# Softmax-denominator inversion in the attention phase: the vector engine's full-width step is divided into quarters over later slots

A Trainium2 kernel in raw Bass, reviewed for correctness before it was run.

## The reference

~~~python
import numpy as np
import jax
import jax.numpy as jnp
def _softmax(x, axis=-1):
    return jax.nn.softmax(x, axis=axis)
def _gelu(x):
    return jax.nn.gelu(x, approximate=True)
def _silu(x):
    return jax.nn.silu(x)
def _sigmoid(x):
    return jax.nn.sigmoid(x)
def _layernorm(x, axis=-1, eps=1e-05):
    m = jnp.mean(x, axis=axis, keepdims=True)
    v = jnp.var(x, axis=axis, keepdims=True)
    return (x - m) / jnp.sqrt(v + eps)
def _scatter_add(tgt, idx, src, axis=0):
    return tgt.at[idx].add(src)
def _segment_sum(src, seg, n):
    return jax.ops.segment_sum(src, seg, n)
kernel_name = 'mk_seq_preln_d1_jaxref_r4_e8a406'
def setup_inputs(seed: int=0):
    np.random.seed(seed)
    _w = jnp.asarray
    def _L0_attn_setup():
        import jax, jax.numpy as jnp
        import numpy as np
        EPS = 1e-10
        def scores_dtype(x):
            return x.dtype
        key = jax.random.key(seed)
        ks = jax.random.split(key, 5)
        B, S, D, N, H = (2, 512, 256, 16, 64)
        init_range = 0.02
        residual = jax.random.normal(ks[0], (B, S, D), dtype=jnp.float32)
        W_key = jax.random.normal(ks[1], (N, D, H), dtype=jnp.float32) * init_range
        W_query = jax.random.normal(ks[2], (N, D, H), dtype=jnp.float32) * init_range
        W_values = jax.random.normal(ks[3], (N, D, H), dtype=jnp.float32) * init_range
        W_output = jax.random.normal(ks[4], (N, H, D), dtype=jnp.float32) * init_range
        return {'residual': residual, 'W_key': W_key, 'W_query': W_query, 'W_values': W_values, 'W_output': W_output, 'Bias_key': jnp.zeros((N, H), jnp.float32), 'Bias_query': jnp.zeros((N, H), jnp.float32), 'Bias_values': jnp.zeros((N, H), jnp.float32), 'Bias_output': jnp.zeros((D,), jnp.float32)}
    _L0_attn_in = _L0_attn_setup()
    def _L0_ffn_setup():
        import jax, jax.numpy as jnp
        import numpy as np
        GROUP = 16
        EPS = 1e-05
        def _dequant(q, scale):
            w = q.astype(jnp.float32) / 7.5 - 1.0
            return w * jnp.repeat(scale, GROUP, axis=1)
        def _qlora_linear(x, q, scale, bias, la, lb):
            w = _dequant(q, scale)
            base = jnp.einsum('btd,od->bto', x, w) + bias
            lora = jnp.einsum('btr,or->bto', jnp.einsum('btd,rd->btr', x, la), lb)
            return base + lora
        def _layernorm(x, g, b):
            mu = jnp.mean(x, axis=-1, keepdims=True)
            var = jnp.mean(jnp.square(x - mu), axis=-1, keepdims=True)
            return (x - mu) * jax.lax.rsqrt(var + EPS) * g + b
        key = jax.random.key(seed)
        ks = jax.random.split(key, 6)
        D, R, B, T = (256, 32, 8, 1024)
        x = jax.random.normal(ks[0], (B, T, D), dtype=jnp.float32)
        qweights = jax.random.randint(ks[1], (6, D, D), 0, 16, dtype=jnp.int32)
        scales = jax.random.uniform(ks[2], (6, D, D // GROUP), dtype=jnp.float32)
        biases = jax.random.normal(ks[3], (6, D), dtype=jnp.float32) * 0.02
        lora_a = jax.random.normal(ks[4], (6, R, D), dtype=jnp.float32) * 0.02
        lora_b = jax.random.normal(ks[5], (6, D, R), dtype=jnp.float32) * 0.02
        ln_gamma = jnp.ones((3, D), dtype=jnp.float32)
        ln_beta = jnp.zeros((3, D), dtype=jnp.float32)
        return {'x': x, 'qweights': qweights, 'scales': scales, 'biases': biases, 'lora_a': lora_a, 'lora_b': lora_b, 'ln_gamma': ln_gamma, 'ln_beta': ln_beta}
    _L0_ffn_in = _L0_ffn_setup()
    _d = {'L0_attn_residual': _L0_attn_in['residual'], 'L0_attn_W_key': _L0_attn_in['W_key'], 'L0_attn_W_query': _L0_attn_in['W_query'], 'L0_attn_W_values': _L0_attn_in['W_values'], 'L0_attn_W_output': _L0_attn_in['W_output'], 'L0_attn_Bias_key': _L0_attn_in['Bias_key'], 'L0_attn_Bias_query': _L0_attn_in['Bias_query'], 'L0_attn_Bias_values': _L0_attn_in['Bias_values'], 'L0_attn_Bias_output': _L0_attn_in['Bias_output'], 'L0_ffn_qweights': _L0_ffn_in['qweights'], 'L0_ffn_scales': _L0_ffn_in['scales'], 'L0_ffn_biases': _L0_ffn_in['biases'], 'L0_ffn_lora_a': _L0_ffn_in['lora_a'], 'L0_ffn_lora_b': _L0_ffn_in['lora_b'], 'L0_ffn_ln_gamma': _L0_ffn_in['ln_gamma'], 'L0_ffn_ln_beta': _L0_ffn_in['ln_beta']}
    _x0 = _d['L0_attn_residual']
    _d['L0_attn_residual'] = jax.random.normal(jax.random.fold_in(jax.random.key(seed), 1), (2, 2048, 256), dtype=_x0.dtype)
    del _x0
    return _d
def reference(L0_attn_residual, L0_attn_W_key, L0_attn_W_query, L0_attn_W_values, L0_attn_W_output, L0_attn_Bias_key, L0_attn_Bias_query, L0_attn_Bias_values, L0_attn_Bias_output, L0_ffn_qweights, L0_ffn_scales, L0_ffn_biases, L0_ffn_lora_a, L0_ffn_lora_b, L0_ffn_ln_gamma, L0_ffn_ln_beta):
    def _L0_attn_ref(residual, W_key, W_query, W_values, W_output, Bias_key, Bias_query, Bias_values, Bias_output):
        import jax, jax.numpy as jnp
        import numpy as np
        EPS = 1e-10
        def scores_dtype(x):
            return x.dtype
        B, S, D = residual.shape
        N, _, H = W_key.shape
        keys = jnp.einsum('bse,neh->bsnh', residual, W_key) + Bias_key
        queries = jnp.einsum('bse,neh->bsnh', residual, W_query) + Bias_query
        values = jnp.einsum('bse,neh->bsnh', residual, W_values) + Bias_values
        scores = jnp.einsum('bknh,bqnh->bnqk', keys, queries) / jnp.sqrt(jnp.asarray(H, scores_dtype(residual)))
        q_idx = jnp.arange(S)[:, None]
        k_idx = jnp.arange(S)[None, :]
        causal_mask = q_idx < k_idx
        scores = jnp.where(causal_mask[None, None, :, :], jnp.asarray(EPS, scores.dtype), scores)
        probs = jax.nn.softmax(scores, axis=3)
        weighted = jnp.einsum('bnqk,bknh->bqnh', probs, values)
        out = jnp.einsum('bqnh,nhe->bqe', weighted, W_output) + Bias_output
        return out
    def _L0_ffn_ref(x, qweights, scales, biases, lora_a, lora_b, ln_gamma, ln_beta):
        import jax, jax.numpy as jnp
        import numpy as np
        GROUP = 16
        EPS = 1e-05
        def _dequant(q, scale):
            w = q.astype(jnp.float32) / 7.5 - 1.0
            return w * jnp.repeat(scale, GROUP, axis=1)
        def _qlora_linear(x, q, scale, bias, la, lb):
            w = _dequant(q, scale)
            base = jnp.einsum('btd,od->bto', x, w) + bias
            lora = jnp.einsum('btr,or->bto', jnp.einsum('btd,rd->btr', x, la), lb)
            return base + lora
        def _layernorm(x, g, b):
            mu = jnp.mean(x, axis=-1, keepdims=True)
            var = jnp.mean(jnp.square(x - mu), axis=-1, keepdims=True)
            return (x - mu) * jax.lax.rsqrt(var + EPS) * g + b
        h = x
        for blk in range(3):
            i0, i1 = (2 * blk, 2 * blk + 1)
            y = _qlora_linear(h, qweights[i0], scales[i0], biases[i0], lora_a[i0], lora_b[i0])
            y = _layernorm(y, ln_gamma[blk], ln_beta[blk])
            y = jax.nn.gelu(y, approximate=False)
            y = _qlora_linear(y, qweights[i1], scales[i1], biases[i1], lora_a[i1], lora_b[i1])
            h = y + h
        return h
    x = L0_attn_residual
    x = x + _L0_attn_ref(_layernorm(x, axis=-1), L0_attn_W_key, L0_attn_W_query, L0_attn_W_values, L0_attn_W_output, L0_attn_Bias_key, L0_attn_Bias_query, L0_attn_Bias_values, L0_attn_Bias_output)
    x = x + _L0_ffn_ref(_layernorm(x, axis=-1), L0_ffn_qweights, L0_ffn_scales, L0_ffn_biases, L0_ffn_lora_a, L0_ffn_lora_b, L0_ffn_ln_gamma, L0_ffn_ln_beta)
    return x
_drawn_inputs = setup_inputs
def setup_inputs(seed=0):
    import zlib
    import numpy as np
    out = dict(_drawn_inputs(seed))
    spreads = {'L0_attn_Bias_key': (0.0, 2.0),
     'L0_attn_Bias_query': (0.0, 0.8),
     'L0_attn_Bias_values': (0.0, 0.1),
     'L0_attn_Bias_output': (0.0, 0.1),
     'L0_ffn_ln_gamma': (1.0, 0.2),
     'L0_ffn_ln_beta': (0.0, 0.1)}
    factors = {'L0_attn_W_key': 8.0,
     'L0_attn_W_query': 8.0,
     'L0_attn_W_values': 8.0,
     'L0_ffn_biases': 7.861,
     'L0_ffn_lora_a': 4.789,
     'L0_ffn_lora_b': 4.694}
    for name, (base, spread) in spreads.items():
        noise = np.random.default_rng([zlib.crc32(name.encode()), seed]).standard_normal(out[name].shape)
        drawn = base * np.exp(spread * noise) if base else spread * noise
        out[name] = jnp.asarray(drawn.astype(out[name].dtype))
    for name, factor in factors.items():
        out[name] = (out[name] * factor).astype(out[name].dtype)
    return out
~~~

## The kernel before

This version passed the check below.

Parts that the change does not touch are left out, as marked.

~~~python
from contextlib import ExitStack
import numpy as np
import concourse.bass as bass
from concourse import mybir
F32 = mybir.dt.float32
F32R = mybir.dt.float32r
BF16 = mybir.dt.bfloat16
I32 = mybir.dt.int32
ALU = mybir.AluOpType
ACT = mybir.ActivationFunctionType
AX = mybir.AxisListType
P = 128
CH = 512
SCORE_SCALE = 0.125
MASKED_RAW = 8e-10
MASKED = 1e-10
NEVER = -1e30
LN_EPS = 1e-5
START = 1
def start_counts(nc, sems):
    with nc.Block() as block:
        @block.sync
# ... lines 23 to 25 left out
def layernorm_and_weights(nc, x, qweights, scales, lora_a, lora_b, xnt, wt):
    n_layers, _, D = qweights.shape
    R = lora_a.shape[1]
# ... lines 29 to 31 left out
    with ExitStack() as ctx:
        def sb(name, shape, dt=F32):
            return ctx.enter_context(nc.sbuf_tensor(name, shape, dt))
        sems = []
        def sem(name):
            sems.append(ctx.enter_context(nc.semaphore(name)))
# ... lines 38 to 56 left out
        ps_w = ctx.enter_context(nc.psum_tensor("a_ps_w", [P, 2, halves * D], F32))
        ps_b = ctx.enter_context(nc.psum_tensor("a_ps_b", [P, CH], F32))
        ps_x = ctx.enter_context(nc.psum_tensor("a_ps_x", [P, 2, halves, CH], F32))
# ... lines 60 to 79 left out
        with nc.Block() as block:
# ... lines 81 to 143 left out
            def _(pe):
# ... lines 145 to 155 left out
                for l in range(n_layers):
                    if l >= 2:
                        pe.wait_ge(wt_ready, START + l - 1)
                    for s in range(halves):
                        for h in range(halves):
                            at = s * D + h * P
                            pe.matmul(ps_w[:, l % 2, at:at + P], w_deq[:, l, h, s * P:(s + 1) * P], ident[:, :],
                                      start=(s == 0 and h == 0), stop=False, skip_group_check=True)
                    if l + 1 < n_layers:
                        turn_lora_b(l + 1)
                    pe.wait_ge(lbt_ready, START + l + 1)
                    for s in range(halves):
                        mm = pe.matmul(ps_w[:, l % 2, s * D:(s + 1) * D], la_in[:, l, s * P:(s + 1) * P],
                                       lbt[:, l % 2], start=False, stop=True, skip_group_check=True)
                    mm.then_inc(w_summed, 1)
                with pe.Fori(0, n_chunks // 2) as i:
                    for b in range(2):
                        pe.wait_ge(xn_done, START + 2 * i + b + 1)
                        pe.wait_ge(xt_ready, START + 2 * i)
                        for s in range(halves):
                            for t in range(4):
                                mm = pe.transpose(ps_x[:, b, s, t * P:(t + 1) * P],
                                                  xn[:, b, t, s * P:(s + 1) * P], ident[:, :])
                        mm.then_inc(x_turned, 1)
            @block.scalar
            def _(act):
                def take_lora_b(l):
                    act.wait_ge(lb_turned, START + l + 1)
                    if l >= 2:
                        act.wait_ge(w_summed, START + l - 1)
                    nc.scalar.copy(lbt[:, l % 2], ps_b[0:R, 0:D]).then_inc(lbt_ready, 1)
                take_lora_b(0)
                for l in range(n_layers):
                    if l + 1 < n_layers:
                        take_lora_b(l + 1)
                    act.wait_ge(w_summed, START + l + 1)
                    nc.scalar.copy(w_t[:, l], ps_w[:, l % 2]).then_inc(wt_ready, 1)
                with act.Fori(0, n_chunks // 2) as i:
                    for b in range(2):
                        act.wait_ge(x_turned, START + 2 * i + b + 1)
                        act.wait_ge(xt_stored[b], START + 16 * i)
                        nc.scalar.copy(xt[:, b], ps_x[:, b]).then_inc(xt_ready, 1)
def tiles_of(group):
    order = [1, 2, 3, 0] if group == 3 else list(range(group + 1))
    out = []
    for chunk in order:
        for half in range(2):
            tile, at = [], 0
            for r in (2 * half, 2 * half + 1):
                q0 = 128 * r if chunk == group else 0
                w = CH - q0
                if at and at + w > CH:
                    at = CH
                tile.append((4 * chunk + r, q0, w, at))
                at += w
            out.append(tile)
    return out
GROUPS = [3, 2, 1, 0]
TILES = [(g, tile) for g in GROUPS for tile in tiles_of(g)]
NT = len(TILES)
FIRST_TILE = {g: min(t for t in range(NT) if TILES[t][0] == g) for g in GROUPS}
LAST_TILE = {g: max(t for t in range(NT) if TILES[t][0] == g) for g in GROUPS}
SLOTS = 6 * NT
NP_SLOTS = 3
def pool_ops_before(t):
    n = 0
    for k in range(min(t, LAST_TILE[1] + 1)):
        n += 2 if k == FIRST_TILE[TILES[k][0]] else 4
    return n
POOL_OPS = pool_ops_before(NT)
def slot_user_before(t):
    if t >= NP_SLOTS:
        return 0, t - NP_SLOTS
    return 1, max(k for k in range(NT) if k % NP_SLOTS == t % NP_SLOTS)
MAX_UNITS = [(h, qb, u, min(CH, 128 * (qb + 1) - CH * u))
             for c in GROUPS for qb in range(4 * c + 3, 4 * c - 1, -1) for u in range(c + 1) for h in range(2)]
NMAX = len(MAX_UNITS)
NPROJ = 12
PROJ_SLOT = [3 * u for u in range(NPROJ)]
MAX_SLOT = 37
LAST_MAX = {c: max(v for v in range(NMAX) if MAX_UNITS[v][1] // 4 == c) for c in GROUPS}
FIN = [("bc", 3, 30), ("vt", 3, 50), ("den", 3, 62), ("bc", 2, 66), ("mt", 3, 72), ("vt", 2, 86),
       ("mt", 2, 96), ("den", 2, 98), ("bc", 1, 101), ("vt", 1, 110), ("mt", 1, 112), ("den", 1, 116),
       ("bc", 0, 118), ("mt", 0, 119), ("den", 0, SLOTS), ("vt", 0, SLOTS)]
NFIN = len(FIN)
FIN_FIRST = [("mt", 3), ("mt", 2), ("mt", 1), ("mt", 0), ("vt", 3), ("vt", 2), ("vt", 1), ("vt", 0)]
NFIRST = len(FIN_FIRST)
def attention(nc, xnt, w_qkv, b_qkv, ot):
    n_chunks, _, halves, _ = xnt.shape
    n_b = n_chunks // 4
    n_pairs = w_qkv[0].shape[0] // 2
    N = n_b * n_pairs
    S = 4 * CH
    with ExitStack() as ctx:
        def sb(name, shape, dt=F32):
            return ctx.enter_context(nc.sbuf_tensor(name, shape, dt))
        sems = []
        def sem(name):
            sems.append(ctx.enter_context(nc.semaphore(name)))
            return sems[-1]
        ident = sb("ident", [P, P])
        ident_bf = sb("ident_bf", [P, P], BF16)
        never_above = sb("never_above", [P, P], BF16)
        mask_q = sb("mask_q", [P, CH])
        ones64 = sb("ones64", [P, 64])
        ones_row = sb("ones_row", [P, CH], BF16)
        select = sb("select", [P, 2, P], F32R)
        keys_after = sb("keys_after", [P, CH])
        masked_bias = sb("masked_bias", [P, 1])
        w_in = sb("w_in", [P, halves, 3, P])
        bias = sb("bias", [P, 3])
        xs = sb("xs", [P, 2, halves, CH])
        hi = [sb(f"hi_{m}", [P, S], F32R) for m in "qk"]
# ... lines 269 to 289 left out
        num = sb("num", [P, CH])
        den = sb("den", [P, CH])
        o_out = sb("o_out", [P, 2, CH])
        ps_s = ctx.enter_context(nc.psum_tensor("ps_s", [P, 2, 2 * CH], F32))
        ps_bg = ctx.enter_context(nc.psum_tensor("ps_bg", [P, 2, CH], F32))
        ps_o = ctx.enter_context(nc.psum_tensor("ps_o", [P, CH], F32))
        ps_fin = ctx.enter_context(nc.psum_tensor("ps_fin", [P, CH], F32))
# ... lines 297 to 299 left out
        consts = sem("consts")
        counted = sem("counted")
        w_loaded = sem("w_loaded")
        xs_loaded = [sem(f"xs_loaded{b}") for b in range(2)]
# ... lines 304 to 312 left out
        fin_written = sem("fin_written")
        fin_read = sem("fin_read")
        s_ready = sem("s_ready")
        p_ready = sem("p_ready")
# ... lines 317 to 322 left out
        num_ready = sem("num_ready")
        o_ready = sem("o_ready")
        o_stored = [sem(f"o_stored{b}") for b in range(2)]
        def cols(c):
            return slice(CH * c, CH * (c + 1))
        def fin_before(i, k):
            return NFIN * i + NFIRST + k
        def fin_index(kind, c):
            return [e[:2] for e in FIN].index((kind, c))
        start_counts(nc, sems)
        with nc.Block() as block:
            @block.sync
            def _(sp):
# ... lines 336 to 349 left out
                def install(j, c):
                    sp.wait_ge(proj_read, START + NPROJ * (j + 1))
                    for h in range(2):
                        own = slice(64 * h, 64 * h + 64)
                        for dst, rows, src in ((qq[h], slice(0, 64), hi[0]), (qq[h], slice(64, 128), lo[0]),
                                               (qm[h], slice(0, 64), hi[0]), (kk[h], slice(0, 64), hi[1]),
                                               (kk[h], slice(64, 128), hi[1]), (kl[h], slice(0, 64), lo[1])):
                            sp.dma_start(dst[rows, cols(c)].bitcast(F32), src[own, cols(c)].bitcast(F32)
                                         ).then_inc(stack_in[c], 16)
                def install_max(c, written):
                    sp.wait_ge(fin_read, START + written)
                    for h in range(2):
                        for r in range(4):
                            at = CH * c + P * r
                            sp.dma_start(qm[h][64:65, at:at + P].bitcast(F32),
                                         m_row[4 * h + r:4 * h + r + 1, c, :].bitcast(F32)).then_inc(row_in[c], 16)
                load_weights(0)
# ... lines 367 to 372 left out
                for c in range(2):
                    load_x(1, c)
                for k, (kind, c) in enumerate(FIN_FIRST):
                    if kind == "mt":
                        install_max(c, k + 1)
                with sp.Fori(0, N) as i:
# ... lines 379 to 383 left out
                    for c in GROUPS:
                        sp.wait_ge(pv_done, START + NT * i + LAST_TILE[c] + 1)
                        install(i + 1, c)
                        install_max(c, fin_before(i, fin_index("mt", c)) + 1)
                        sp.wait_ge(o_ready, START + 4 * i + (3 - c) + 1)
                        sp.dma_start(ot[i // n_pairs, i % n_pairs, 3 - c], o_out[:, c % 2]).then_inc(o_stored[c % 2], 16)
                for b in range(2):
# ... lines 391 to 397 left out
            def _(pool):
# ... lines 399 to 408 left out
                g.affine_select(out=tri, in_=tri, compare_op=ALU.is_ge, fill=NEVER,
                                base=0, pattern=[[-1, P]], channel_multiplier=1).then_inc(shaped, 1)
                pool.wait_ge(counted, START + 1)
                for h in range(2):
                    col = partial[:, h, 15, 4:5]
                    g.affine_select(out=col, in_=col, compare_op=ALU.not_equal, fill=NEVER,
                                    base=-(P - 1), pattern=[[0, 1]], channel_multiplier=1).then_inc(shaped, 1)
                with pool.Fori(0, N) as i:
                    n = 0
                    for t in range(LAST_TILE[1] + 1):
                        group, tile = TILES[t]
                        pool.wait_ge(p_ready, START + 2 * NT * i + 2 * t + 2)
                        if t == FIRST_TILE[group]:
                            if group == 1:
                                pool.wait_ge(fin_written, START + fin_before(i, fin_index("den", 3)) + 1)
                            else:
                                pool.wait_ge(fin_written, START + fin_before(i, 0))
                            for h in range(2):
                                pr = probs[h][:, t % NP_SLOTS]
                                g.tensor_tensor(acc[h][:, group % 2, :], pr[:, 0:CH], pr[:, CH:2 * CH], ALU.add).then_inc(added, 1)
                            n += 2
                            continue
                        for kb, q0, w, at in tile:
                            for h in range(2):
                                pool.wait_ge(added, START + POOL_OPS * i + n - 1)
                                g.tensor_tensor(acc[h][:, group % 2, q0:q0 + w], acc[h][:, group % 2, q0:q0 + w],
                                                probs[h][:, t % NP_SLOTS, at:at + w], ALU.add).then_inc(added, 1)
                                n += 1
            @block.tensor
            def _(pe):
# ... lines 439 to 461 left out
                def turn_max(j, c, before):
                    pe.wait_ge(max_ready, START + 4 * j + (3 - c) + 1)
                    pe.wait_ge(fin_read, START + before)
                    pe.matmul(ps_fin[0:8, 0:P], neg_max[:, c, :], ident[:, :],
                              start=True, stop=True).then_inc(fin_written, 1)
                def turn_values(c, before):
                    pe.wait_ge(fin_read, START + before)
                    for r in range(4):
                        mm = pe.transpose(ps_fin[:, r * P:(r + 1) * P], vt[:, CH * c + r * P:CH * c + (r + 1) * P],
                                          ident[:, :])
                    mm.then_inc(fin_written, 1)
                def spread_max(group, before):
                    pe.wait_ge(fin_read, START + before)
                    for h in range(2):
                        mm = pe.matmul(ps_fin[:, :], select[:, h, :], qm[h][:, cols(group)],
                                       start=(h == 0), stop=(h == 1))
                    mm.then_inc(fin_written, 1)
                def denominators(i, group, before):
                    pe.wait_ge(fin_read, START + before)
                    if group:
                        pe.wait_ge(added, START + POOL_OPS * i + pool_ops_before(LAST_TILE[group] + 1))
# ... lines 483 to 485 left out
                    else:
                        for t in range(FIRST_TILE[0], NT):
                            for kb, q0, w, at in TILES[t][1]:
                                for h in range(2):
                                    mm = pe.matmul(ps_fin[64 * h:64 * h + 64, q0:q0 + w], ones64[:, :],
                                                   probs[h][:, t % NP_SLOTS, at:at + w],
                                                   start=(kb == 0), stop=(kb == 3), skip_group_check=True)
                    mm.then_inc(fin_written, 1)
                def scores_wait(i, t, h):
                    group, tile = TILES[t]
                    if h == 0 and t == FIRST_TILE[group]:
                        pe.wait_ge(row_in[group], START + 128 * (i + 1))
                    if h == 0 and t == 0:
                        for c in (3, 2, 1):
                            pe.wait_ge(stack_in[c], START + 192 * (i + 1))
                    if h == 0 and t == LAST_TILE[3] - 1:
                        pe.wait_ge(stack_in[0], START + 192 * (i + 1))
                def scores(t, h, n):
                    group, tile = TILES[t]
                    kb, q0, w, at = tile[n]
                    q = slice(CH * group + q0, CH * (group + 1))
                    diagonal = kb // 4 == group
                    out = ps_s[:, h, at:at + w]
                    pe.matmul(out, kk[h][:, kb * P:(kb + 1) * P], qq[h][:, q], start=True, stop=False,
                              skip_group_check=True)
                    mm = pe.matmul(out, kl[h][:, kb * P:(kb + 1) * P], qm[h][:, q], start=False,
                                   stop=not diagonal, skip_group_check=True)
                    if diagonal:
                        mm = pe.matmul(ps_s[:, h, at:at + P], ident_bf[:, :], never_above[:, :], start=False,
                                       stop=True, skip_group_check=True)
                    if n == 1:
                        mm.then_inc(s_ready, 1)
                def weighted(i, t, n):
                    group, tile = TILES[t]
                    kb, q0, w, at = tile[n]
                    if n == 0:
                        pe.wait_ge(p_ready, START + 2 * NT * i + 2 * t + 2)
                        if t == FIRST_TILE[group]:
                            pe.wait_ge(num_ready, START + 4 * i + (3 - group))
                    first = t == FIRST_TILE[group] and n == 0
                    last = t == LAST_TILE[group] and n == 1
                    for h in range(2):
                        mm = pe.matmul(ps_o[64 * h:64 * h + 64, q0:q0 + w], v[:, kb, 64 * h:64 * h + 64],
                                       probs[h][:, t % NP_SLOTS, at:at + w], start=first, stop=last,
                                       skip_group_check=True)
                    if n == 1:
                        mm.then_inc(pv_done, 1)
                def between(i, n):
# ... lines 534 to 536 left out
                    if MAX_SLOT <= n < MAX_SLOT + NMAX:
                        max_unit(i + 1, n - MAX_SLOT)
                    for k, (kind, c, at) in enumerate(FIN):
                        if at != n:
                            continue
                        before = fin_before(i, k)
                        if kind == "bc":
                            spread_max(c, before)
                        elif kind == "vt":
                            turn_values(c, before)
                        elif kind == "den":
                            denominators(i, c, before)
                        else:
# ... lines 550 to 553 left out
                for n in range(NMAX):
                    max_unit(0, n)
                for k, (kind, c) in enumerate(FIN_FIRST):
                    if kind == "mt":
                        turn_max(0, c, k)
                    else:
# ... lines 560 to 564 left out
                with pe.Fori(0, N) as i:
                    for t in range(NT):
# ... lines 567 to 573 left out
                        for n in range(2):
                            weighted(i, t, n)
                            between(i, 6 * t + 4 + n)
                    between(i, SLOTS)
            @block.scalar
            def _(act):
                def high(j, u):
# ... lines 581 to 585 left out
                    nc.scalar.activation(hi[m][:, cols(c)], ps_bg[:, u % 2, :], ACT.Identity,
                                         bias=bias[:, m:m + 1]).then_inc(hi_ready, 1)
                def evacuate(j, kind, c, written):
                    act.wait_ge(fin_written, START + written)
                    if kind == "vt":
                        nc.scalar.copy(v[:, 4 * c:4 * c + 4, :].rearrange("p b h -> p (b h)"), ps_fin[:, :]
                                       ).then_inc(fin_read, 1)
                    elif kind == "mt":
                        act.wait_ge(row_in[c], START + 128 * j)
                        nc.scalar.copy(m_row[:, c, :], ps_fin[0:8, 0:P]).then_inc(fin_read, 1)
                def masked_weight(i, group, written):
                    act.wait_ge(fin_written, START + written)
                    act.wait_ge(step, START + 3 * (4 * i + 3 - group))
                    nc.scalar.activation(e0[:, :], ps_fin[:, :], ACT.Exp, bias=masked_bias[:, 0:1],
                                         scale=SCORE_SCALE).then_inc(fin_read, 1)
                act.wait_ge(w_loaded, START + 144)
                for u in range(NPROJ):
                    high(0, u)
                act.wait_ge(consts, START + 1)
                for k, (kind, c) in enumerate(FIN_FIRST):
                    evacuate(0, kind, c, k + 1)
                with act.Fori(0, N) as i:
                    for t in range(NT):
                        group, tile = TILES[t]
                        width = tile[1][3] + tile[1][2]
                        for h in range(2):
                            act.wait_ge(s_ready, START + 2 * NT * i + 2 * t + h + 1)
                            if h == 0:
                                ago, k = slot_user_before(t)
                                if ago == 0:
                                    act.wait_ge(pv_done, START + NT * i + k + 1)
                                if ago == 0 and k <= LAST_TILE[1]:
                                    act.wait_ge(added, START + POOL_OPS * i + pool_ops_before(k + 1))
                                if ago == 1:
                                    act.wait_ge(fin_written, START + fin_before(i, 0))
                                    act.wait_ge(added, START + POOL_OPS * i)
                            nc.scalar.activation(probs[h][:, t % NP_SLOTS, 0:width], ps_s[:, h, 0:width], ACT.Exp,
                                                 scale=SCORE_SCALE).then_inc(p_ready, 1)
                        for n in range(6 * t, 6 * t + 6 + (t == NT - 1)):
                            for u in range(NPROJ):
                                if PROJ_SLOT[u] == n:
                                    high(i + 1, u)
                            for k, (kind, c, at) in enumerate(FIN):
                                if at == n:
                                    if kind == "bc":
                                        masked_weight(i, c, fin_before(i, k) + 1)
                                    elif kind != "den":
                                        evacuate(i + 1, kind, c, fin_before(i, k) + 1)
            @block.vector
            def _(dve):
# ... lines 636 to 641 left out
                                        ALU.add).then_inc(proj_read, 1)
                        return
                    dve.wait_ge(hi_ready, START + 8 * j + 2 * c + m + 1)
                    e.scalar_tensor_tensor(lo[m][:, cols(c)], ps_bg[:, u % 2, :], bias[:, m:m + 1],
                                           hi[m][:, cols(c)].bitcast(F32), ALU.add, ALU.subtract
                                           ).then_inc(proj_read, 1)
                    if m == 0:
                        for h in range(2):
                            own = slice(64 * h, 64 * h + 64)
                            e.tensor_copy(q_pad[h][own, cols(c)], hi[0][own, cols(c)].bitcast(F32))
                    else:
                        e.tensor_copy(k_bf[:, cols(c)], hi[1][:, cols(c)].bitcast(F32)).then_inc(bf_ready, 1)
                def take_max(j, n):
                    h, qb, u, w = MAX_UNITS[n]
                    dve.wait_ge(max_scores, START + NMAX * j + n + 1)
                    if u == qb // 4:
                        e.memset(wait_here[:, n % 4:n % 4 + 1], 0.0)
                    to = partial[:, h, qb, u:u + 1]
                    if u == qb // 4:
                        e.tensor_tensor_reduce(junk[:, n % 2, 0:w], ps_bg[:, n % 2, 0:w], mask_q[:, CH - w:CH], 1.0,
                                               3 * NEVER, ALU.add, ALU.max, to).then_inc(max_read, 1)
                    else:
                        e.reduce_max(to, ps_bg[:, n % 2, 0:w], AX.X).then_inc(max_read, 1)
                    c = qb // 4
                    if n == LAST_MAX[c]:
                        dve.wait_ge(max_read, START + NMAX * j + n + 1)
                        e.tensor_reduce(neg_max[:, c, :].rearrange("p (h r) -> p h r", h=2),
                                        partial[:, :, 4 * c:4 * c + 4, :], AX.X, ALU.max,
                                        negate=True).then_inc(max_ready, 1)
                def scan(j, c):
                    e.tensor_tensor_scan(out=v_sum[:, cols(c)], data0=ones_row[:, :], data1=vt[:, cols(c)],
                                         initial=0.0, op0=ALU.mult, op1=ALU.add).then_inc(sums_ready, 1)
                    dve.wait_ge(sums_ready, START + 4 * j + (3 - c) + 1)
                    if c < 3:
                        dve.wait_ge(tail_ready, START + 4 * j + (3 - c))
                    e.tensor_tensor(v_tail[:, c:c + 1], v_tail[:, c + 1:c + 2], v_sum[:, CH * c + CH - 1:CH * c + CH],
                                    ALU.add).then_inc(tail_ready, 1)
                def masked_part(i, group, read):
                    dve.wait_ge(fin_read, START + read)
                    base = 3 * (4 * i + 3 - group)
                    dve.wait_ge(tail_ready, START + 4 * (i + 1))
                    e.tensor_scalar(e0[:, :], e0[:, :], 1.0, None, ALU.min).then_inc(step, 1)
                    dve.wait_ge(step, START + base + 1)
                    e.scalar_tensor_tensor(masked_num[:, :], v_sum[:, cols(group)], v_tail[:, group:group + 1],
                                           e0[:, :], ALU.subtract, ALU.mult).then_inc(step, 1)
                    e.scalar_tensor_tensor(masked_den[:, :], keys_after[:, :], float(CH * (3 - group)),
                                           e0[:, :], ALU.add, ALU.mult).then_inc(step, 1)
                def take_numerator(i, group):
                    dve.wait_ge(pv_done, START + NT * i + LAST_TILE[group] + 1)
                    dve.wait_ge(step, START + 3 * (4 * i + 3 - group) + 2)
                    e.tensor_tensor(num[:, :], ps_o[:, :], masked_num[:, :], ALU.subtract).then_inc(num_ready, 1)
                def normalise(i, group, written):
                    n = 4 * i + 3 - group
                    dve.wait_ge(fin_written, START + written)
                    dve.wait_ge(step, START + 3 * n + 3)
                    e.tensor_tensor(den[:, :], ps_fin[:, :], masked_den[:, :], ALU.add).then_inc(fin_read, 1)
                    dve.wait_ge(fin_read, START + written)
                    e.reciprocal(den[:, :], den[:, :]).then_inc(counted, 1)
                    dve.wait_ge(counted, START + 1 + n + 1)
                    dve.wait_ge(num_ready, START + n + 1)
                    dve.wait_ge(o_stored[group % 2], START + 16 * (2 * i + (3 - group) // 2))
                    e.tensor_tensor(o_out[:, group % 2, :], num[:, :], den[:, :], ALU.mult).then_inc(o_ready, 1)
                e.memset(partial[:, :, :, 0:4], 3 * NEVER)
                e.memset(partial[:, :, :, 4:5], MASKED_RAW)
                e.memset(ones_row[:, :], 1.0).then_inc(counted, 1)
                for h in range(2):
                    e.memset(q_pad[h][:, :], 0.0)
                    e.memset(qm[h][64:128, :].bitcast(F32), 0.0)
                    e.memset(kl[h][64:128, :].bitcast(F32), 0.0)
                    e.memset(select[:, h, :].bitcast(F32), 0.0)
                e.memset(ones64[:, :], 1.0)
                e.memset(v_tail[:, :], 0.0)
                e.memset(masked_bias[:, :], MASKED)
                e.memset(neg_max[:, :, :], 0.0).then_inc(set_up, 1)
                dve.wait_ge(set_up, START + 1)
                for h in range(2):
                    e.memset(kl[h][64:65, :].bitcast(F32), 1.0)
                    e.memset(select[64:65, h, 64 * h:64 * h + 64].bitcast(F32), 1.0)
                dve.wait_ge(counted, START + 1)
                e.tensor_tensor_scan(out=num[:, :], data0=ones_row[:, :], data1=ones_row[:, :], initial=0.0,
                                     op0=ALU.mult, op1=ALU.add).then_inc(set_up, 1)
                dve.wait_ge(set_up, START + 2)
                dve.wait_ge(shaped, START + 6)
                e.tensor_scalar(keys_after[:, :], num[:, :], -1.0, float(CH), ALU.mult, ALU.add).then_inc(consts, 1)
                dve.wait_ge(consts, START + 1)
                dve.wait_ge(w_loaded, START + 144)
                for u in range(NPROJ):
                    low(0, u)
                for n in range(NMAX):
                    take_max(0, n)
                for c in GROUPS:
                    scan(0, c)
                with dve.Fori(0, N) as i:
                    for n in range(SLOTS + 1):
                        for g in (3, 2, 1):
                            if n == 6 * (LAST_TILE[g] + 1):
                                take_numerator(i, g)
                        for u in range(NPROJ):
                            if PROJ_SLOT[u] == n:
                                low(i + 1, u)
                        if MAX_SLOT <= n < MAX_SLOT + NMAX:
                            take_max(i + 1, n - MAX_SLOT)
                        for k, (kind, c, at) in enumerate(FIN):
                            if at == n:
                                if kind == "bc":
                                    masked_part(i, c, fin_before(i, k) + 1)
                                elif kind == "den":
                                    if c == 0:
                                        take_numerator(i, 0)
                                    normalise(i, c, fin_before(i, k) + 1)
                                elif kind == "vt":
                                    scan(i + 1, c)
def feed_forward(nc, x, ot, wt, w_out, b_out, biases, gamma, beta, out):
    n_chunks = x.shape[0]
    D = w_out.shape[1]
    halves = D // P
    n_pairs = w_out.shape[0] // P
    n_blk = gamma.shape[0]
    with ExitStack() as ctx:
        def sb(name, shape, dt=F32):
            return ctx.enter_context(nc.sbuf_tensor(name, shape, dt))
        sems = []
        def sem(name):
            sems.append(ctx.enter_context(nc.semaphore(name)))
            return sems[-1]
        ident = sb("c_ident", [P, P])
        minus_half = sb("c_minus_half", [P, 4])
        wo = sb("c_wo", [P, n_pairs, D])
        w = sb("c_w", [P, 2 * n_blk, halves, D])
        b_out_row = sb("c_b_out_row", [P, D])
        b1_row = sb("c_b1_row", [P, n_blk, D])
        b2 = sb("c_b2", [P, n_blk, halves])
        ga = sb("c_ga", [P, n_blk, halves])
        be = sb("c_be", [P, n_blk, halves])
        o_in = [sb(f"c_o_in{L}", [P, n_pairs, CH]) for L in range(2)]
        x_in = [sb(f"c_x_in{L}", [P, 4, D]) for L in range(2)]
        xb = [sb(f"c_xb{L}", [P, 4, D]) for L in range(2)]
        x1 = [sb(f"c_x1{L}", [P, 4, D]) for L in range(2)]
        y = [sb(f"c_y{L}", [P, 4, D]) for L in range(2)]
        z = [sb(f"c_z{L}", [P, 4, D]) for L in range(2)]
        ht = [sb(f"c_ht{L}", [P, halves, CH]) for L in range(2)]
        yt = [sb(f"c_yt{L}", [P, halves, CH]) for L in range(2)]
        fin = [sb(f"c_fin{L}", [P, 4, D]) for L in range(2)]
        stats = [sb(f"c_stats{L}", [P, 4, 6]) for L in range(2)]
        mv = [sb(f"c_mv{L}", [P, 4, 2]) for L in range(2)]
        var_eps = [sb(f"c_var{L}", [P, 4]) for L in range(2)]
        rstd = [sb(f"c_rstd{L}", [P, 4]) for L in range(2)]
        ps_y = [ctx.enter_context(nc.psum_tensor(f"c_ps_y{L}", [P, 4, D], F32)) for L in range(2)]
        ps_t = [ctx.enter_context(nc.psum_tensor(f"c_ps_t{L}", [P, halves, CH], F32)) for L in range(2)]
        wait_here = sb("c_wait_here", [P, 1])
        zeroed = sem("c_zeroed")
        ident_ready = sem("c_ident_ready")
        w_loaded = sem("c_w_loaded")
        o_loaded = [sem(f"c_o_loaded{L}") for L in range(2)]
        x_loaded = [sem(f"c_x_loaded{L}") for L in range(2)]
        xb_ready = [sem(f"c_xb_ready{L}") for L in range(2)]
        y_summed = [sem(f"c_y_summed{L}") for L in range(2)]
        y_taken = [sem(f"c_y_taken{L}") for L in range(2)]
        stats_done = [sem(f"c_stats_done{L}") for L in range(2)]
        mv_done = [sem(f"c_mv_done{L}") for L in range(2)]
# ... lines 802 to 809 left out
        YS = 2 + n_blk
        ZS = 1 + n_blk
# ... lines 812 to 823 left out
        with nc.Block() as block:
# ... lines 825 to 868 left out
            def _(pe):
# ... lines 870 to 879 left out
                with pe.Fori(0, n_chunks // 2) as i:
                    for L in range(2):
                        pe.wait_ge(o_loaded[L], START + 16 * i + 16)
                        pe.wait_ge(y_taken[L], START + YS * i)
                        for t in range(4):
                            for a in range(n_pairs):
                                mm = pe.matmul(ps_y[L][:, t, :], o_in[L][:, a, t * P:(t + 1) * P], wo[:, a, :],
                                               start=(a == 0 and t % 2 == 0), stop=(a == n_pairs - 1),
                                               skip_group_check=True)
                        mm.then_inc(y_summed[L], 1)
                    for L in range(2):
                        turn_z(i, 0, L)
                    for k in range(n_blk):
                        for L in range(2):
# ... lines 894 to 898 left out
                            for t in range(4):
                                for s in range(halves):
                                    mm = pe.matmul(ps_y[L][:, t, :], ht[L][:, s, t * P:(t + 1) * P], w[:, 2 * k, s, :],
                                                   start=(s == 0 and t % 2 == 0), stop=(s == halves - 1),
                                                   skip_group_check=True)
                            mm.then_inc(y_summed[L], 1)
# ... lines 905 to 987 left out
def program(nc, residual, w_key, w_query, w_values, w_output, b_key, b_query, b_values, b_output,
            qweights, scales, biases, lora_a, lora_b, ln_gamma, ln_beta, out):
    B, S, D = residual.shape
# ... lines 991 to 994 left out
    xnt = nc.dram_tensor("xn_turned", [n_chunks, P, halves, CH], F32).ap()
    wt = nc.dram_tensor("weights_turned", [qweights.shape[0], P, halves, D], F32).ap()
    ot = nc.dram_tensor("heads_turned", [B, n_pairs, 4, P, CH], F32).ap()
# ... lines 998 to 1002 left out
_INS = ["L0_attn_residual", "L0_attn_W_key", "L0_attn_W_query", "L0_attn_W_values", "L0_attn_W_output",
# ... lines 1004 to 1006 left out
def kernel(**inputs):
# ... lines 1008 to 1011 left out
    for name in _INS:
        a = np.ascontiguousarray(inputs[name])
        arrays[f"in_{name}"] = a
        args.append(nc.dram_tensor(f"in_{name}", a.shape, mybir.dt.from_np(a.dtype), kind="ExternalInput").ap())
    shape = arrays["in_L0_attn_residual"].shape
    args.append(nc.dram_tensor("out_0", shape, F32, kind="ExternalOutput").ap())
# ... lines 1018 to 1021 left out
~~~

## The change

The change stops one long reciprocal from holding up the vector engine in the attention loop. After the denominator sum is taken from PSUM, `den` is inverted in four 128-column pieces, placed one slot (`GAP`) apart among the running-max work, and the numerator is scaled after the last piece. Slots past the end of a pair are clamped to `SLOTS`, so the last group does everything in the closing slot. A wait on `o_ready` keeps the next numerator from overwriting `num` before the delayed normalise has read it.

~~~diff
--- before.py
+++ after.py
@@ -214,8 +214,9 @@
 TILES = [(g, tile) for g in GROUPS for tile in tiles_of(g)]
 NT = len(TILES)
 FIRST_TILE = {g: min(t for t in range(NT) if TILES[t][0] == g) for g in GROUPS}
 LAST_TILE = {g: max(t for t in range(NT) if TILES[t][0] == g) for g in GROUPS}
+GAP = 1
 SLOTS = 6 * NT
 NP_SLOTS = 3
 def pool_ops_before(t):
     n = 0
@@ -688,17 +689,23 @@
                                            e0[:, :], ALU.add, ALU.mult).then_inc(step, 1)
                 def take_numerator(i, group):
                     dve.wait_ge(pv_done, START + NT * i + LAST_TILE[group] + 1)
                     dve.wait_ge(step, START + 3 * (4 * i + 3 - group) + 2)
+                    dve.wait_ge(o_ready, START + 4 * i + 3 - group)
                     e.tensor_tensor(num[:, :], ps_o[:, :], masked_num[:, :], ALU.subtract).then_inc(num_ready, 1)
-                def normalise(i, group, written):
+                def denominator(i, group, written):
                     n = 4 * i + 3 - group
                     dve.wait_ge(fin_written, START + written)
                     dve.wait_ge(step, START + 3 * n + 3)
                     e.tensor_tensor(den[:, :], ps_fin[:, :], masked_den[:, :], ALU.add).then_inc(fin_read, 1)
-                    dve.wait_ge(fin_read, START + written)
-                    e.reciprocal(den[:, :], den[:, :]).then_inc(counted, 1)
-                    dve.wait_ge(counted, START + 1 + n + 1)
+                def invert(i, group, quarter, written):
+                    if quarter == 0:
+                        dve.wait_ge(fin_read, START + written)
+                    part = den[:, P * quarter:P * (quarter + 1)]
+                    e.reciprocal(part, part).then_inc(counted, 1)
+                def normalise(i, group):
+                    n = 4 * i + 3 - group
+                    dve.wait_ge(counted, START + 1 + 4 * (n + 1))
                     dve.wait_ge(num_ready, START + n + 1)
                     dve.wait_ge(o_stored[group % 2], START + 16 * (2 * i + (3 - group) // 2))
                     e.tensor_tensor(o_out[:, group % 2, :], num[:, :], den[:, :], ALU.mult).then_inc(o_ready, 1)
                 e.memset(partial[:, :, :, 0:4], 3 * NEVER)
@@ -741,15 +748,21 @@
                                 low(i + 1, u)
                         if MAX_SLOT <= n < MAX_SLOT + NMAX:
                             take_max(i + 1, n - MAX_SLOT)
                         for k, (kind, c, at) in enumerate(FIN):
+                            for quarter in range(4):
+                                if kind == "den" and n == min(at + GAP * (quarter + 1), SLOTS):
+                                    if quarter == 0 and at == n:
+                                        take_numerator(i, 0)
+                                        denominator(i, 0, fin_before(i, k) + 1)
+                                    invert(i, c, quarter, fin_before(i, k) + 1)
+                                    if quarter == 3:
+                                        normalise(i, c)
                             if at == n:
                                 if kind == "bc":
                                     masked_part(i, c, fin_before(i, k) + 1)
-                                elif kind == "den":
-                                    if c == 0:
-                                        take_numerator(i, 0)
-                                    normalise(i, c, fin_before(i, k) + 1)
+                                elif kind == "den" and at < SLOTS:
+                                    denominator(i, c, fin_before(i, k) + 1)
                                 elif kind == "vt":
                                     scan(i + 1, c)
 def feed_forward(nc, x, ot, wt, w_out, b_out, biases, gamma, beta, out):
     n_chunks = x.shape[0]
~~~

## The check

The check is the build for the chip, then a run in the instruction-level simulator with its race detector on. The run must end, and the outputs must be finite and agree with the reference within bounds. The ways it can end:

A. it passes
B. a data race: two accesses to the same memory (SBUF, PSUM or DRAM) that nothing orders, a PSUM bank conflict among them
C. a semaphore race: a wait that different increments can meet, or an increment or clear that is not ordered with a wait and can change what the wait sees
D. deadlock or hang: instructions wait on each other for ever, whether the build finds the cycle, the simulator stops, or the run times out
E. NaN or inf turns up in an output or on the way
F. wrong values: finite, but they differ from the reference by more than the check allows
G. a read of memory that was never written or still holds another tile's data, or an access out of bounds
H. the build refuses the kernel: no space, an operand or instruction that the hardware rules do not allow, or a check of the builder such as low-precision accumulation
I. the chip stops the program with an error

## The review, before the run

**Slot schedule.** The groups have 8, 6, 4 and 2 tiles, so NT = 20 and SLOTS = 120.
- `den` 3 sums at slot 62, inverts at 63 to 66 and normalises at 66.
- `den` 2 sums at 98, inverts at 99 to 102 and normalises at 102.
- `den` 1 sums at 116, inverts at 117 to 120 and normalises at 120.
- `den` 0 clamps all four quarters to 120. The branch `quarter == 0 and at == n` supplies its numerator and sum, and `at < SLOTS` prevents a second call.

At slot 120, FIN order puts `den` 1 (k=11) before `den` 0 (k=14). `normalise(i, 1)` is therefore issued before `take_numerator(i, 0)` overwrites `num`.

**`num`, the riskiest buffer.** Previously, every normalise came before the next group's `masked_part`, so the `step` wait in `take_numerator` also covered the old read of `num`. Now `normalise(i, 2)` at 102 follows `masked_part(i, 1)` at 101, and `normalise(i, 1)` at 120 follows `masked_part(i, 0)` at 118. The new line `dve.wait_ge(o_ready, START + 4 * i + 3 - group)` closes this. Group 1 waits for 4i+2, which is groups 3 and 2 done; group 0 waits for 4i+3. Group 3 waits for 4i, all of the previous pair.

**`den`.** `denominator` has no wait on the previous multiply of its own. Each one follows its group's `take_numerator` in program order (48 before 62, 84 before 98, 108 before 116, and the same slot for group 0). The `o_ready` wait there also orders the earlier read of `den`. The sum-to-reciprocal dependency is covered by `fin_read` at quarter 0; later quarters are behind that wait. The quarters are disjoint.

**`counted`.** Setup leaves START+1. Each group adds four, so group n ends at START+1+4(n+1), exactly the new wait. Every increment above START comes from the vector engine. The pool's visible wait for START+1 is a setup wait, and `shaped` orders it before the loop. The final value is 258 with N = 16; `p_ready` already reaches 641.

**`fin_read`.** There is still one increment per denominator, in the same slot. ACT may add the next one before the wait at 117 runs. That next increment needs `spread_max`, which waits for the denominator's own increment, so the threshold cannot be met early.

**`masked_num` and `masked_den`.** `masked_part(i, 0)` at 118 now runs before the `num_ready` wait of group 1. The `fin_read` wait at 117 is met by a vector instruction later than `take_numerator(i, 1)`, so that read is finished. The same holds at 99 for group 2. `masked_den` is read at 62, 98 and 116, before each rewrite at 66, 101 and 118. The setup already relies on this in-order completion: `partial` is published by the increment on the `ones_row` memset.

**Deadlock.** Only `o_ready` and the reciprocal counts move later. The SP engine consumes `o_ready`, and its downstream loads serve the next pair. `normalise(i, 1)` needs `o_stored[1]` at 16(2i+1), the group 3 store, which needs only group 3's `o_ready` and slot 72's max row. `normalise(i, 2)` needs the previous pair's group 0 store. Each self-wait on `o_ready` names an instruction issued earlier. `num_ready`, which TensorE waits for, keeps its slot.

**`o_out`.** The `o_stored` wait is kept with the same counts, and SP still reads after `o_ready`.

**PSUM.** `ps_fin` and `ps_o` have the same readers in the same slots with the same releases.

**Operands and numerics.** Each part is `[128, 128]` fp32 in SBUF starting at partition 0, in place as before. The four quarters cover 512 columns, and the arithmetic is unchanged. The new wait expressions are affine in `i`, using forms the kernel already uses.

The place deserving least trust is slot 120, where group 1's last quarter and all of group 0 share `num` and `den`. FIN order plus the `o_ready` wait settles it.

Chances: A 0.91, B 0.04, C 0.01, D 0.02, E 0.003, F 0.01, G 0.002, H 0.004, I 0.001.

Forecast: A.

## The result

The version passed the check.

## An earlier try

An earlier version of this change failed with a data race:

~~~text
RaceCondition: Single-core race (core 0)
WRITE(num) without proper synchronization with prior op READ(num) which is DVE instruction #526, but this WRITE is only synchronized with DVE instructions through #525.
Prior Instruction I-3806 : DVE TensorTensor wait:S[o_stored1]>=R[DVE_tmp_3803] out=[dt.float32@o_out_set+512:[[1024, 128], [1, 512]]] in=[dt.float32@num_set:[[512, 128], [1, 512]], dt.float32@den_set:[[512, 128], [1, 512]]] op=AluOpType.mult  update:S[o_ready]++1
Current Instruction I-3813 : DVE TensorTensor wait:S[step]>=R[DVE_tmp_3810] out=[dt.float32@num_set:[[512, 128], [1, 512]]] in=[dt.float32@ps_o_set:[[512, 128], [1, 512]], dt.float32@masked_num_set:[[512, 128], [1, 512]]] op=AluOpType.subtract  update:S[num_ready]++1
~~~

From that version to this one:

~~~diff
--- before.py
+++ after.py
@@ -684,18 +684,19 @@
                     e.tensor_scalar(e0[:, :], e0[:, :], 1.0, None, ALU.min).then_inc(step, 1)
                     dve.wait_ge(step, START + base + 1)
                     e.scalar_tensor_tensor(masked_num[:, :], v_sum[:, cols(group)], v_tail[:, group:group + 1],
                                            e0[:, :], ALU.subtract, ALU.mult).then_inc(step, 1)
                     e.scalar_tensor_tensor(masked_den[:, :], keys_after[:, :], float(CH * (3 - group)),
                                            e0[:, :], ALU.add, ALU.mult).then_inc(step, 1)
                 def take_numerator(i, group):
                     dve.wait_ge(pv_done, START + NT * i + LAST_TILE[group] + 1)
                     dve.wait_ge(step, START + 3 * (4 * i + 3 - group) + 2)
+                    dve.wait_ge(o_ready, START + 4 * i + 3 - group)
                     e.tensor_tensor(num[:, :], ps_o[:, :], masked_num[:, :], ALU.subtract).then_inc(num_ready, 1)
                 def denominator(i, group, written):
                     n = 4 * i + 3 - group
                     dve.wait_ge(fin_written, START + written)
                     dve.wait_ge(step, START + 3 * n + 3)
                     e.tensor_tensor(den[:, :], ps_fin[:, :], masked_den[:, :], ALU.add).then_inc(fin_read, 1)
                 def invert(i, group, quarter, written):
                     if quarter == 0:
                         dve.wait_ge(fin_read, START + written)
~~~

## Why

**The `num` handover decides it.** In the old code `normalise(i, 1)` ran at slot 116, before `masked_part(i, 0)` at slot 118. The `step` wait in `take_numerator(i, 0)` names the second increment of that `masked_part`. It therefore also covered the earlier read of `num`.

With the quarters, the multiply of group 1 moves to slot 120 and follows that `masked_part`. The `step` wait now names an instruction issued before the read that it used to protect.

The earlier try is this version without one line, and it shows the result. The detector reports a write of `num` that waits on `step`, after a read of `num` by a multiply that waits on `o_stored1`. That semaphore and the output `o_out+512` fit groups 3 and 1.

Group 3's multiply is at slot 66. `LAST_MAX[3]` is unit 31, so slot 68 holds a vector wait on `max_read`, well before the next numerator at 84. Group 1's multiply is followed in slot 120 directly by `take_numerator(i, 0)`. This fits "only synchronized with DVE instructions through #525" with the multiply as #526. By the code, #525 is then the last quarter's reciprocal, which the multiply's own `counted` wait names.

The cure is `dve.wait_ge(o_ready, START + 4 * i + 3 - group)`. `o_ready` rises once per normalise, four times a trip, on the multiply itself. For group 0 the threshold START+4i+3 is met only when group 1's multiply of that trip is done. One less would be met by group 2's multiply and leave the race open; that is not run.

**`den` is covered by the same wait.** `denominator(i, 0)` overwrites `den` in slot 120, right after `take_numerator(i, 0)`. Its own waits, on `fin_written` and `step`, do not name group 1's multiply. The new wait, just ahead in program order, does. Calling `denominator` before `take_numerator` there would lose that cover; that is not run.

**Counts.** `counted` stands at START+1 after setup and gains four per group, so `START + 1 + 4 * (n + 1)` needs all four quarters. Keeping the old `n + 1` would let group 3's wait in the first trip be met after one quarter; that is not run. At quarter 0, `fin_read` must include the denominator's own increment. A later one cannot stand in, because TensorE fills `ps_fin` again only after that count is reached.

**`masked_num` and `masked_den`.** `masked_part(i, 0)` now runs before group 1's `num_ready` wait. Its wait `START + base + 1` on `step` names its own first instruction, issued after `take_numerator(i, 1)` at 108 and the denominator at 116. The detector's message counts vector instructions "through" a number, so a wait on a later one covers the earlier ones.

**No cycle.** Group 1's multiply, first in code order, waits for group 3's store. That store needs group 3's `o_ready` from slot 66 and the max row of slot 72. The new wait in `take_numerator(i, 0)`, later in code order, names that multiply.

**What is not settled.** The runs do not show whether the new wait is needed at slot 48. In any trip slot 108 comes before slot 120, and the only report shown is for the pair that fits slot 120. Another `GAP`, and any gain in speed, are not run.

## On a chip

The VectorE page of the Trainium skill reports, for the cases measured on trn2, stale reads when a Vector instruction reads what the one just before it wrote with no semaphore between them, so the `fin_read` and `counted` waits matter there too; nothing shown says whether the earlier write-after-read on `num` would go wrong on silicon. The same page gives a fixed cost per Vector instruction, so whether four short reciprocals help is left for a timed run.

## The review in hindsight

The review forecast A and was right. The deciding step was to compare the new slots with the old order: it saw that `normalise(i, 1)` at 120 follows `masked_part(i, 0)` at 118, so the `step` wait no longer covers the read of `num`. It then matched the new `o_ready` threshold to that multiply by count. It also named slot 120 as the place deserving least trust, and the earlier try's race fits exactly that place.

It went further than `num` and found that `denominator` has no wait of its own on the previous multiply, and that the same line covers `den`.

One passage is thinner than the rest. For `masked_den` it lists reads at 62, 98 and 116 "before each rewrite at 66, 101 and 118". That is code order, not a wait, and it leaves out group 0's read at 120 against the rewrite at slot 30 of the next trip. The quarter-0 `fin_read` wait after each denominator, and the `step` wait inside `masked_part`, supply the missing order.

## What to carry to other kernels

When an instruction is moved later, list the waits that covered its reads only because later instructions signalled after it. A count on another semaphore can keep its value and lose its meaning, as `step` did here for `num`. Make the overwriting instruction wait on a completion count of the moved read, and check every buffer it reads, since one wait may have to serve two of them. When one increment becomes several, recompute every threshold on that semaphore.
